# A change to a kernel

A Trainium2 kernel in raw Bass. Each change is traced through the code before it is run; then its result is given, and at the end why.

## The inputs

From the reference program:

~~~python
kernel_name = 'mk_prb_d1_jaxref_r4_186c12'
_drawn_inputs = setup_inputs
def setup_inputs(seed: int=0):
    np.random.seed(seed)
    _w = jnp.asarray
    def _L0_attn_setup():
        import jax, jax.numpy as jnp
        import numpy as np
        B, N, DIM, H = (2, 512, 256, 16)
        DH = DIM // H
        SCALE = DH ** (-0.5)
        def _rotary_emb(n, d, dtype):
            inv_freq = 1.0 / 10000.0 ** (jnp.arange(0, d, 2, dtype=jnp.float32) / d)
            freqs = jnp.outer(jnp.arange(n, dtype=jnp.float32), inv_freq)
            return jnp.concatenate([freqs, freqs], axis=-1).astype(dtype)
        def _rotate_half(x):
            x1, x2 = jnp.split(x, 2, axis=-1)
            return jnp.concatenate([-x2, x1], axis=-1)
        def _apply_rotary(freqs, t):
            return t * jnp.cos(freqs) + _rotate_half(t) * jnp.sin(freqs)
        key = jax.random.key(seed)
        ks = jax.random.split(key, 4)
        x = jax.random.normal(ks[0], (B, N, DIM), dtype=jnp.float32)
        Wq = jax.random.normal(ks[1], (DIM, DIM), dtype=jnp.float32) * DIM ** (-0.5)
        Wkv = jax.random.normal(ks[2], (DIM, DIM), dtype=jnp.float32) * DIM ** (-0.5)
        Wout = jax.random.normal(ks[3], (DIM, DIM), dtype=jnp.float32) * DIM ** (-0.5)
        bout = jnp.zeros((DIM,), dtype=jnp.float32)
        return {'x': x, 'Wq': Wq, 'Wkv': Wkv, 'Wout': Wout, 'bout': bout}
    _L0_attn_in = _L0_attn_setup()
    def _L0_ffn_setup():
        import jax, jax.numpy as jnp
        import numpy as np
        DIM = 256
        HIDDEN = 768
        SCALE = 1.0 / 127.0
        def _dequant(w_int, dtype):
            return w_int.astype(dtype) * jnp.asarray(SCALE, dtype)
        key = jax.random.key(seed)
        k_x, k_g, k_u, k_d = jax.random.split(key, 4)
        x = jax.random.normal(k_x, (4, 512, DIM), dtype=jnp.float32)
        w_gate = jax.random.randint(k_g, (HIDDEN, DIM), -127, 128, dtype=jnp.int32)
        w_up = jax.random.randint(k_u, (HIDDEN, DIM), -127, 128, dtype=jnp.int32)
        w_down = jax.random.randint(k_d, (DIM, HIDDEN), -127, 128, dtype=jnp.int32)
        return {'x': x, 'w_gate': w_gate, 'w_up': w_up, 'w_down': w_down}
    _L0_ffn_in = _L0_ffn_setup()
    _d = {'L0_attn_x': _L0_attn_in['x'], 'L0_attn_Wq': _L0_attn_in['Wq'], 'L0_attn_Wkv': _L0_attn_in['Wkv'], 'L0_attn_Wout': _L0_attn_in['Wout'], 'L0_attn_bout': _L0_attn_in['bout'], 'L0_ffn_w_gate': _L0_ffn_in['w_gate'], 'L0_ffn_w_up': _L0_ffn_in['w_up'], 'L0_ffn_w_down': _L0_ffn_in['w_down']}
    _x0 = _d['L0_attn_x']
    _d['L0_attn_x'] = jax.random.normal(jax.random.fold_in(jax.random.key(seed), 1), (4, 1024, 256), dtype=_x0.dtype)
    del _x0
    return _d
def setup_inputs(seed=0):
    import zlib
    import numpy as np
    out = dict(_drawn_inputs(seed))
    spreads = {'L0_attn_bout': (0.0, 0.8)}
    factors = {'L0_attn_Wq': 8.0, 'L0_attn_Wkv': 8.0, 'L0_attn_Wout': 8.0}
    for name, (base, spread) in spreads.items():
        noise = np.random.default_rng([zlib.crc32(name.encode()), seed]).standard_normal(out[name].shape)
        drawn = base * np.exp(spread * noise) if base else spread * noise
        out[name] = jnp.asarray(drawn.astype(out[name].dtype))
    for name, factor in factors.items():
        out[name] = (out[name] * factor).astype(out[name].dtype)
    return out
~~~

## The kernel

This version passes the check below. Parts that the changes do not touch are left out, as marked.

~~~python
from contextlib import ExitStack
import numpy as np
import concourse.bass as bass
from concourse import mybir
ALU = mybir.AluOpType
ACT = mybir.ActivationFunctionType
AX = mybir.AxisListType
F32 = mybir.dt.float32
BF16 = mybir.dt.bfloat16
FP16 = mybir.dt.float16
I32 = mybir.dt.int32
P = 128
BATCH, SEQ, DIM = 4, 1024, 256
HEADS, DH = 16, 16
HIDDEN = 768
EPS = 1e-5
DEQUANT = 1.0 / 127.0
H_SCALE = 0.25
CHUNK = 512
CT = CHUNK // P
CPB = SEQ // CHUNK
BT = SEQ // P
NCHUNK = BATCH * CPB
KD = DIM // P
KH = HIDDEN // P
HG = HEADS * DH // P
HPG = P // DH
PAIRS = BATCH * HEADS // 2
PPB = HEADS // 2
RING = 4
STEPS = BT
NPART = 2
PROD = 3 * DH
MPARTS = 3
ROWS = PROD + MPARTS
HEAD_ROWS = 64
M_UNIT = (2.0 ** 15, 2.0 ** 5, 1.0)
MAXES = 2 * BT
LEAD = 11
T_AT = 6
INV_AT = 3
TILE_AT = 3
FIRST_SLOT = 2
FIRST = FIRST_SLOT * STEPS + 1
TURNS = PAIRS // RING - 1
LAG = 10
TILES_FROM = (LAG - FIRST_SLOT) // RING
LAST = FIRST_SLOT + TURNS * RING
CREDIT = 2
QH = SEQ // CHUNK
PER_STEP = 2 * QH
def build(nc, x, w_q, w_kv, w_out, b_out, w_gate, w_up, w_down, rope, ident, out):
    xt = x.rearrange("b (t p) d -> b p t d", p=P)
    out_t = out.rearrange("b (t p) d -> b p t d", p=P)
    parts_d = nc.dram_tensor("parts_d", [2, BATCH * HEADS, NPART * DH, SEQ], FP16).ap()
    o_d = nc.dram_tensor("o_d", [BATCH, HG, P, SEQ], F32).ap()
    o_heads = o_d.rearrange("b g (h d) (q n) -> (b g h) d q n", d=DH, q=QH)
    inv_d = nc.dram_tensor("inv_d", [BATCH * HEADS, SEQ], F32).ap()
    inv_groups = inv_d.rearrange("(b g h) n -> b g h n", g=HG, h=HPG)
    with ExitStack() as ctx:
        def sb(name, shape, dt):
            return ctx.enter_context(nc.sbuf_tensor(name, shape, dt))
        def sem(name):
            return ctx.enter_context(nc.semaphore(name))
        identf = sb("identf", [P, P], F32)
        identh = sb("identh", [P, P], FP16)
# ... lines 67 to 74 left out
        wo = sb("wo", [P, HG, DIM], F32)
# ... lines 76 to 79 left out
        x_all = sb("x_all", [P, BATCH * BT, DIM], F32)
# ... lines 81 to 88 left out
        def carve(words, dt, pattern=None, **dims):
            a = arena[:, used[0]:used[0] + words]
            used[0] += words
            if dt != F32:
                a = a.bitcast(dt)
            return a.rearrange(pattern, **dims) if pattern else a
# ... lines 95 to 114 left out
        negmax = [sb(f"negmax{i}", [P, QH, 2, BT], F32) for i in range(2)]
        rowmax = [sb(f"rowmax{i}", [P, 2, BT], F32) for i in range(2)]
# ... lines 117 to 119 left out
        mparts = [sb(f"mparts{i}", [P, P], FP16) for i in range(2)]
        mrows = [sb(f"mrows{i}", [MPARTS * MAXES, P], FP16) for i in range(2)]
        used[0] = 0
        probs = [carve(CHUNK, F32) for _ in range(2 * PER_STEP)]
        vstage = [carve(2 * BT * 2 * DH, F32, "p (a k n) -> p a k n", a=2, k=BT) for _ in range(2)]
        osb = [carve(CHUNK, F32) for _ in range(2)]
        sums = [carve(SEQ * 2 // P, F32) for _ in range(2)]
# ... lines 127 to 129 left out
        atile = [carve(HG * P, F32, "p (g n) -> p g n", g=HG) for _ in range(2)]
        res = [carve(DIM, F32) for _ in range(2)]
# ... lines 132 to 137 left out
        ps = ctx.enter_context(nc.psum_tensor("ps", [P, 8, CHUNK], F32))
# ... lines 139 to 180 left out
        max_done = sem("max_done")
        rowmax_done = sem("rowmax_done")
        msplit = sem("msplit")
        msplit_done = sem("msplit_done")
        mturned = sem("mturned")
        mrows_done = sem("mrows_done")
        m_in = [sem(f"m_in{i}") for i in range(RING)]
        scores_done = sem("scores_done")
        exp_done = sem("exp_done")
        v_staged = sem("v_staged")
        pv_done = sem("pv_done")
        o_copied = sem("o_copied")
# ... lines 193 to 195 left out
        tile_in = [sem(f"tile_in{i}") for i in range(2)]
        divided = sem("divided")
        wout_done = sem("wout_done")
        res_done = sem("res_done")
        res_free = [sem(f"res_free{i}") for i in range(2)]
        last_in = [sem(f"last_in{i}") for i in range(2)]
        last_divided = sem("last_divided")
# ... lines 203 to 205 left out
        def bank_proj(t):
            return ps[:, t, :]
        def bank_gate(j):
            return ps[:, (4 + 2 * j) % 8, :]
        def bank_up(j):
            return ps[:, (5 + 2 * j) % 8, :]
        def bank_x(k):
            return ps[:, k, :]
        def bank_turn(g):
            return ps[:, 2 + g, :]
        def bank_down(t):
            return ps[:, 6 + t // 2, (t % 2) * DIM:(t % 2 + 1) * DIM]
        def score_bank(s, j):
            return 4 + (4 * ((s - FIRST) % (RING * STEPS)) + j) % 3
        def bank_user_before(s, j):
            back = 1
            while True:
                n = 4 * s + j - back
                if n < 0:
                    return None
                if score_bank(n // 4, n % 4) == score_bank(s, j):
                    return back
                back += 1
        def late_tile(ls):
            at = (TILE_AT, TILE_AT + 2)
            if ls % STEPS not in at:
                return None
            n = LAST - LAG + 2 * (ls // STEPS - FIRST_SLOT) + at.index(ls % STEPS)
            return n, n % 2
        @block.sync
        def _(sp):
            def store_chunk(b, s):
                c = b * CPB + s
                for g in range(4):
                    sp.wait_ge(lo_done, 4 * c + g + 1)
                    for k in range(NPART):
                        dst = parts_d[g // HG, bass.ds((b * HG + g % HG) * HPG, HPG), k * DH:(k + 1) * DH,
                                      s * CHUNK:(s + 1) * CHUNK]
                        sp.dma_start(dst, parts[g][:, k, :]).then_inc(parts_stored[g], 16)
            def load_pair(p, ring):
                for a in range(2):
                    top = HEAD_ROWS * a
                    q = parts_d[0, bass.ds(2 * p + a, 1), :, :].rearrange("o r n -> (o r) n")
                    k = parts_d[1, bass.ds(2 * p + a, 1), :, :].rearrange("o r n -> (o r) n")
                    for tile, first, part in ((qs, 0, q[0:DH, :]), (qs, DH, q), (ks, 0, k), (ks, 2 * DH, k[0:DH, :])):
                        n = part.shape[0]
                        sp.dma_start(tile[ring][top + first:top + first + n, :], part).then_inc(stacks_in[ring], 16)
            def load_mrows(p, slot):
                sp.wait_ge(mrows_done, p + 1)
                n = MPARTS * BT
                for a in range(2):
# ... lines 257 to 259 left out
            def store_o(p, slot):
                sp.wait_ge(o_copied, p + 1)
                sp.dma_start(sums[slot % 2], osb[slot % 2][DH:DH + 32 * (PER_STEP - 1) + 1:32, :]
                             ).then_inc(o_stored[slot % 2], 16)
                for j in range(PER_STEP):
                    half, a = j // 2, j % 2
                    sp.dma_start(o_heads[bass.ds(2 * p + a, 1), :, half, :].rearrange("o d n -> (o d) n"),
                                 osb[slot % 2][32 * j:32 * j + DH, :]).then_inc(o_stored[slot % 2], 16)
            def store_inv(p, slot):
                sp.wait_ge(inv_done, p + 1)
                for half in range(QH):
                    tok = slice(half * CHUNK, (half + 1) * CHUNK)
                    sp.dma_start(inv_d[bass.ds(2 * p, 2), tok], invs[slot % 2][half * HEAD_ROWS:(half + 1) * HEAD_ROWS, :]
                                 ).then_inc(inv_stored[slot % 2], 16)
# ... lines 274 to 301 left out
            for i in range(RING):
                for a in range(2):
                    top = HEAD_ROWS * a + PROD
                    sp.dma_start(ks[i][top:top + MPARTS, :], unit_rows[:, :]).then_inc(units_in, 16)
            store_chunk(0, 0)
            with sp.Fori(0, BATCH - 1) as i:
# ... lines 308 to 317 left out
            def slot(p, j, load, rows, tiles):
                for b, t, n, k in tiles:
                    sp.wait_ge(divided, CREDIT + n - 1)
                    if n is tiles[0][2]:
                        m = (j + 1) % 2
                        sp.wait_ge(inv_stored[m], 16 * QH * ((p - 3 - m) // 2 + 1))
                    load_tile(b, t, k)
                if not isinstance(p, int) or p >= 1:
                    store_o(p - 1, j - 1)
                if load:
                    if not isinstance(p, int) or p >= 2:
                        sp.wait_ge(scores_done, PER_STEP * STEPS * (p - 1))
                    load_pair(p + 2, (j + 2) % RING)
                if not isinstance(p, int) or p >= 1:
                    store_inv(p - 1, j - 1)
                for b, t, n, k in tiles:
                    store_res(b, t, n, k)
                if rows:
                    load_mrows(p + 1, j + 1)
# ... lines 337 to 367 left out
        def _(pe):
# ... lines 369 to 420 left out
            def chunk(c, last):
                project(c)
                gate_up(c)
                if not last:
                    pe.wait_ge(hid_done, KH * c + 3)
                    turn_x(c + 1)
                turn_qk(c)
                down(c)
# ... lines 429 to 432 left out
            pe.wait_ge(wmax_done, 2)
            pe.matmul(ps[:, 7, 0:2], onesf[:, :], wmax[:, :], start=True, stop=True).then_inc(wsum_done, 1)
            pe.wait_ge(weights_ready, 4)
            chunk(0, False)
            with pe.Fori(0, BATCH - 1) as i:
                for s in (1, 2):
                    chunk(i * CPB + s, False)
            chunk(NCHUNK - 1, True)
            def turn_max(p, slot_of):
                pe.wait_ge(msplit_done, p + 1)
                pe.transpose(ps[:, 0, 0:P // 2].bitcast(FP16), mparts[slot_of % 2][:, :], identh[:, :]
                             ).then_inc(mturned, 1)
            def scores(turn, ls, half):
                s = turn * RING * STEPS + ls
                ring = (ls // STEPS) % RING
                kt = ls % STEPS
                if kt == 0 and half == 0:
                    pe.wait_ge(m_in[ring], 32 * (turn + ls // (RING * STEPS) + 1))
                back = bank_user_before(ls, 2 * half + 1)
                if back is not None:
                    pe.wait_ge(exp_done, PER_STEP * s + 2 * half + 1 - back + 1)
                for a in range(2):
                    top = HEAD_ROWS * a
                    pe.matmul(ps[:, score_bank(ls, 2 * half + a), :], ks[ring][top:top + ROWS, kt * P:(kt + 1) * P],
                              qs[ring][top:top + ROWS, half * CHUNK:(half + 1) * CHUNK], start=True, stop=True
                              ).then_inc(scores_done, 1)
            def values(s, ls, p):
                kt = ls % STEPS
                if kt == 0:
                    pe.wait_ge(v_staged, p + 1)
                    pe.wait_ge(o_copied, p)
                pe.wait_ge(exp_done, PER_STEP * (s + 1))
                for j in range(PER_STEP):
                    mm = pe.matmul(ps[32 * j:32 * j + 32, 7, :], vstage[(ls // STEPS) % 2][:, j % 2, kt, :],
                                   probs[PER_STEP * (ls % 2) + j], start=(kt == 0), stop=(kt == STEPS - 1))
                mm.then_inc(pv_done, 1)
            def maxima(turn, m, h):
                pl, kt = m // STEPS, m % STEPS
                p, ring, k = turn * RING + pl, pl % RING, 2 * kt + h
                n = MAXES * p + k
                if k == 0:
                    pe.wait_ge(stacks_in[ring], 16 * 8 * (turn + pl // RING + 1))
                if not isinstance(n, int) or n >= 2:
                    pe.wait_ge(max_done, n - 1)
                for a in range(2):
                    top = HEAD_ROWS * a
                    mm = pe.matmul(ps[:, 2 * h + a, :], qs[ring][top:top + PROD, kt * P:(kt + 1) * P],
                                   ks[ring][top:top + PROD, h * CHUNK:(h + 1) * CHUNK], start=True, stop=True)
                mm.then_inc(max_scores, 1)
            def project_tile(n, k):
                pe.wait_ge(divided, CREDIT + n + 1)
                for g in range(HG):
                    mm = pe.matmul(ps[:, 0, 0:DIM], atile[k][:, g, :], wo[:, g, :], start=(g == 0), stop=(g == HG - 1))
                mm.then_inc(wout_done, 1)
            def step(turn, ls, last_turn=False, tile=None):
                s = turn * RING * STEPS + ls
                p = turn * RING + ls // STEPS
                m = ls + LEAD
                more = not last_turn or m < RING * STEPS
                if ls % STEPS == T_AT and more_pairs(ls, last_turn):
                    even = min(2 * m - 1, MAXES * RING) if last_turn else 2 * m - 1
                    pe.wait_ge(max_done, MAXES * turn * RING + even)
                    if last_turn and m >= RING * STEPS:
                        pe.wait_ge(res_done, late_tile(ls - 1)[0] + 1)
                    turn_max(p + 1, ls // STEPS + 1)
                if tile:
                    even = min(2 * m - 1, MAXES * RING) if last_turn else 2 * m - 1
                    pe.wait_ge(max_done, MAXES * turn * RING + even)
                    if last_turn:
                        pe.wait_ge(res_done, tile[0])
                        pe.wait_ge(mrows_done, PAIRS if ls >= (RING - 1) * STEPS else min(p + 1 + (ls % STEPS > T_AT), PAIRS))
                    project_tile(*tile)
                scores(turn, ls, 0)
                if more:
                    if ls % STEPS == T_AT and more_pairs(ls, last_turn):
                        pe.wait_ge(mrows_done, p + 2)
                    if tile:
                        pe.wait_ge(res_done, tile[0] + 1)
                    maxima(turn, m, 0)
                scores(turn, ls, 1)
                if more:
                    maxima(turn, m, 1)
                if not (isinstance(s, int) and s == 0):
                    values(s - 1, ls - 1, turn * RING + (ls - 1) // STEPS)
            def more_pairs(ls, last_turn):
                return not last_turn or ls // STEPS + 1 < RING
            pe.wait_ge(units_in, 16 * 2 * RING)
            pe.wait_ge(y_done, CT * NCHUNK)
            pe.wait_ge(lo_done, 4 * NCHUNK)
            for m in range(LEAD):
                if m == T_AT + LEAD - STEPS:
                    pe.wait_ge(max_done, 2 * m - 1)
                    turn_max(0, 0)
                    pe.wait_ge(mrows_done, 1)
                for h in range(2):
                    maxima(0, m, h)
            for ls in range(FIRST):
# ... lines 530 to 532 left out
                    step(i, ls)
            with pe.Fori(0, TURNS - TILES_FROM) as i:
                for ls in range(FIRST, FIRST + RING * STEPS):
                    j = ls // STEPS - FIRST_SLOT
                    step(i + TILES_FROM, ls, tile=(i * RING + j, j % 2) if ls % STEPS == TILE_AT else None)
            for ls in range(FIRST, RING * STEPS):
                step(TURNS, ls, True, late_tile(ls))
            values(PAIRS * STEPS - 1, RING * STEPS - 1, PAIRS - 1)
            pe.wait_ge(exp_done, PER_STEP * PAIRS * STEPS)
            pe.wait_ge(o_copied, PAIRS)
            pe.wait_ge(res_done, (BATCH - 1) * BT)
            for t in range(BT):
                pe.wait_ge(last_divided, t // CT + 1)
                for g in range(HG):
                    mm = pe.matmul(ps[:, t, 0:DIM], olast[t // CT][:, g, t % CT * P:(t % CT + 1) * P], wo[:, g, :],
                                   start=(g == 0), stop=(g == HG - 1))
                mm.then_inc(wout_done, 1)
        @block.scalar
        def _(act):
            def copy_x(c):
                for k in range(KD):
                    act.wait_ge(xT_ready, KD * c + k + 1)
                    act.activation(xnT[:, k, :], bank_x(k), ACT.Copy).then_inc(xT_copied, 1)
                    act.activation(xh[:, k, :], bank_x(k), ACT.Copy).then_inc(xT_copied, 1)
            def silu(c, j):
                act.wait_ge(gate_done, KH * c + j + 1)
                act.wait_ge(hid_done, KH * c + max(j - 1, 0))
                act.activation(gact[j % 2][:, :], bank_gate(j), ACT.Silu, scale=DEQUANT).then_inc(silu_done, 1)
            def high(c, j):
                if j == 0:
# ... lines 563 to 565 left out
            def chunk(c, last):
                for j in range(KH):
                    silu(c, j)
                    if j >= 1:
                        high(c, j - 1)
                high(c, KH - 1)
                if isinstance(c, int) and c == 0:
                    roots(BT, BATCH * BT)
                if not last:
                    copy_x(c + 1)
                for g in range(4):
                    act.wait_ge(turned, 4 * c + g + 1)
                    act.wait_ge(parts_stored[g], 16 * NPART * c)
                    act.activation(parts[g][:, 0, :], bank_turn(g), ACT.Copy).then_inc(hi_done, 1)
            def roots(a, b):
                act.wait_ge(var_done, b + 1)
                act.activation(std[:, a:b], mv[:, a:b, 1], ACT.Sqrt, bias=epsb[:, 0:1]).then_inc(std_done, 1)
            roots(0, BT)
            act.wait_ge(ratio_done, 1)
            act.activation(scale[:, 0:1], ratio[:, 1:2], ACT.Sqrt, scale=4.0).then_inc(root_done, 1)
            act.wait_ge(weights_ready, 4)
            copy_x(0)
            chunk(0, False)
            with act.Fori(0, BATCH - 1) as i:
                for s in (1, 2):
                    chunk(i * CPB + s, False)
            chunk(NCHUNK - 1, True)
            def exps(turn, ls):
                s = turn * RING * STEPS + ls
                if not (isinstance(s, int) and s <= 1):
                    act.wait_ge(pv_done, s - 1)
                for j in range(PER_STEP):
                    act.wait_ge(scores_done, PER_STEP * s + j + 1)
                    act.activation(probs[PER_STEP * (ls % 2) + j], ps[:, score_bank(ls, j), :], ACT.Exp
                                   ).then_inc(exp_done, 1)
            def copy_o(p, slot, turn):
                act.wait_ge(pv_done, STEPS * (p + 1))
                if not (isinstance(p, int) and p < 2):
                    act.wait_ge(o_stored[slot % 2], 16 * (PER_STEP + 1) * (turn * (RING // 2) + slot // 2))
                act.activation(osb[slot % 2], ps[:, 7, :], ACT.Copy).then_inc(o_copied, 1)
            act.wait_ge(y_done, CT * NCHUNK)
            for g in range(4):
                act.wait_ge(parts_stored[g], 16 * NPART * NCHUNK)
            def steps(turn, first, end):
                for ls in range(first, end):
                    exps(turn, ls)
                    if ls % STEPS == 0 and ls:
                        q = ls // STEPS - 1
                        copy_o(turn * RING + q, q, turn)
            steps(0, 0, FIRST)
            with act.Fori(0, TURNS) as i:
                steps(i, FIRST, FIRST + RING * STEPS)
            steps(TURNS, FIRST, RING * STEPS)
            copy_o(PAIRS - 1, RING - 1, TURNS)
        @block.vector
        def _(dve):
            dve.memset(epsb[:, :], EPS).then_inc(var_done, 1)
            def moments(first, n):
                for t in range(first, first + n):
                    if t % CT == 0:
                        dve.wait_ge(x_in[t // CT], 16)
                    dve.bn_stats(stats[:, t, :], x_all[:, t, :]).then_inc(stats_done, 1)
                    if t > first:
                        dve.wait_ge(stats_done, t)
# ... lines 630 to 676 left out
            def chunk(turn, s, last):
                c = turn * CPB + s
                for t in range(CT):
                    rotate(c, s, t)
                    if t >= 1:
                        rotated(c, t - 1)
                rotated(c, CT - 1)
                if not last:
                    dve.wait_ge(xT_ready, KD * (c + 1))
                    normalise(turn, s + 1)
                for j in range(KH):
                    dve.wait_ge(silu_done, KH * c + j + 1)
                    dve.wait_ge(up_done, KH * c + j + 1)
                    dve.wait_ge(hh_done, KH * c + max(j - 2, 0))
                    dve.wait_ge(hl_done, KH * c + max(j - 2, 0))
                    dve.scalar_tensor_tensor(hid[j % 3][:, :], bank_up(j), DEQUANT * H_SCALE, gact[j % 2][:, :],
                                             ALU.mult, ALU.mult).then_inc(hid_done, 1)
                    if isinstance(c, int) and c == 0:
                        moments(BT + 4 * j, 4)
                if isinstance(c, int) and c == 0:
                    inverse(1, BT, BATCH * BT)
                if not last:
                    low_x(c + 1)
                for g in range(4):
                    dve.wait_ge(hi_done, 4 * c + g + 1)
                    dve.tensor_tensor(parts[g][:, 1, :], bank_turn(g), parts[g][:, 0, :], ALU.subtract
                                      ).then_inc(lo_done, 1)
                for t in range(CT):
                    dve.wait_ge(down_done, CT * c + t // 2 * 2 + 2)
                    if t == 0:
                        dve.wait_ge(biased, CT * (c + 1))
                    row = x_all[:, bass.ds(turn * BT + s * CT + t, 1), :].rearrange("p o d -> p (o d)")
                    dve.scalar_tensor_tensor(row, bank_down(t), DEQUANT / H_SCALE, row, ALU.mult, ALU.add
                                             ).then_inc(y_done, 1)
# ... lines 711 to 741 left out
            def maxima(turn, m, h):
                pl, kt = m // STEPS, m % STEPS
                k = 2 * kt + h
                p = turn * RING + pl
                n = MAXES * p + k
                dve.wait_ge(max_scores, n + 1)
                dve.tensor_reduce(negmax[pl % 2][:, h, :, kt], ps[:, 2 * h:2 * h + 2, :],
                                  AX.X, ALU.max, negate=True).then_inc(max_done, 1)
                if k == MAXES - 1:
                    if not (isinstance(p, int) and p < 2):
                        dve.wait_ge(msplit_done, p - 1)
                    dve.wait_ge(max_done, n + 1)
                    dve.tensor_tensor(rowmax[pl % 2][:, :, :], negmax[pl % 2][:, 0, :, :], negmax[pl % 2][:, 1, :, :],
                                      ALU.min).then_inc(rowmax_done, 1)
            def rows(p, slot, turn):
                dve.wait_ge(mturned, p + 1)
                if not (isinstance(p, int) and p < 2):
                    dve.wait_ge(m_in[(slot - 2) % RING], 32 * (turn + (slot - 2) // RING + 1))
                n = MPARTS * MAXES
                dve.tensor_copy(mrows[slot % 2][:, :], ps[0:n, 0, 0:P // 2].bitcast(FP16)).then_inc(mrows_done, 1)
            def invert(p, slot):
                dve.wait_ge(o_stored[slot % 2], 16 * (PER_STEP + 1) * pairs_before(p, slot))
                if not isinstance(p, int) or p >= 2:
                    dve.wait_ge(inv_stored[slot % 2], 16 * QH * (pairs_before(p, slot) - 1))
                dve.reciprocal(invs[slot % 2], sums[slot % 2]).then_inc(inv_done, 1)
            def pairs_before(p, slot):
                return (p - slot % 2) // 2 + 1
            def add_tile(n, k, row):
                dve.wait_ge(wout_done, CREDIT + n + 1)
                dve.wait_ge(res_free[k], 16 * ((n - k) // 2 + 1))
                dve.tensor_tensor(res[k], ps[:, 0, 0:DIM], x_all[:, bass.ds(row, 1), :].rearrange("p o d -> p (o d)"),
                                  ALU.add).then_inc(res_done, 1)
            def step(turn, ls, last_turn=False, tile=None):
                m = ls + LEAD
                q = ls // STEPS
                if ls % STEPS == T_AT and (not last_turn or q + 1 < RING):
                    rows(turn * RING + q + 1, q + 1, turn)
                if tile:
                    add_tile(*tile, tile[0])
                if not last_turn or m < RING * STEPS:
                    maxima(turn, m, 0)
                    maxima(turn, m, 1)
                if ls % STEPS == INV_AT and (q or not isinstance(turn, int)):
                    invert(turn * RING + q - 1, q - 1)
            for m in range(LEAD):
                if m == T_AT + LEAD - STEPS:
                    rows(0, 0, 0)
                maxima(0, m, 0)
                maxima(0, m, 1)
            for ls in range(FIRST):
                step(0, ls)
            with dve.Fori(0, TILES_FROM) as i:
                for ls in range(FIRST, FIRST + RING * STEPS):
                    step(i, ls)
            with dve.Fori(0, TURNS - TILES_FROM) as i:
                for ls in range(FIRST, FIRST + RING * STEPS):
                    j = ls // STEPS - FIRST_SLOT
                    step(i + TILES_FROM, ls, tile=(i * RING + j, j % 2) if ls % STEPS == TILE_AT else None)
            for ls in range(FIRST, RING * STEPS):
                step(TURNS, ls, True, late_tile(ls))
            invert(PAIRS - 1, PAIRS - 1)
            for k in range(CPB):
                dve.wait_ge(last_in[k], 16 * (1 + HG))
                dve.tensor_tensor(olast[k], olast[k], ilast[k], ALU.mult).then_inc(last_divided, 1)
            for t in range(BT):
                dve.wait_ge(wout_done, CREDIT + (BATCH - 1) * BT + t + 1)
                dve.tensor_tensor(rlast[:, t, :], ps[:, t, 0:DIM], x_all[:, (BATCH - 1) * BT + t, :], ALU.add
                                  ).then_inc(last_res, 1)
        @block.gpsimd
        def _(pool):
            pool.memset(onesf[:, :], 1.0).then_inc(ones_set, 1)
            for k in range(MPARTS):
                if k:
                    pool.wait_ge(units_set, k)
                pool.memset(unit_rows[0:MPARTS - k, :], M_UNIT[MPARTS - 1 - k]).then_inc(units_set, 1)
            for k, unit in enumerate((1.0 / M_UNIT[0], M_UNIT[0], 1.0 / M_UNIT[1], M_UNIT[1])):
                pool.memset(munit[:, k, :, :], unit)
# ... lines 819 to 822 left out
            def chunk(c):
                for j in range(KH):
                    pool.wait_ge(hh_done, KH * c + j + 1)
                    pool.tensor_tensor(hl[:, j, :], hid[j % 3][:, :], hh[:, j, :], ALU.subtract).then_inc(hl_done, 1)
# ... lines 827 to 837 left out
            def split_max(p, slot):
# ... lines 839 to 853 left out
                pool.wait_ge(msplit, n + 5)
                pool.tensor_tensor(mp[:, :, 2, :], mrest[:, :, :], mwhole[:, :, :], ALU.subtract).then_inc(msplit_done, 1)
            pool.wait_ge(y_done, CT * NCHUNK)
            for g in range(4):
# ... lines 858 to 865 left out
            def divide(n, k):
                pool.wait_ge(tile_in[k], 16 * (1 + HG) * ((n - k) // 2 + 1))
                pool.wait_ge(wout_done, CREDIT + n - 1)
                pool.tensor_tensor(atile[k], otile[k], itile[k], ALU.mult).then_inc(divided, 1)
            def slot(turn, j, tiles):
                for tile in tiles:
                    divide(*tile)
                q = j + 1
                p = turn * RING + q
                if isinstance(p, int) and p >= PAIRS:
                    return
                split_max(p, q)
                pool.wait_ge(pv_done, STEPS * (p - 1))
                stage_values(p, p // PPB, q, p % PPB)
            for j in range(FIRST_SLOT):
# ... lines 881 to 900 left out
def kernel(L0_attn_x, L0_attn_Wq, L0_attn_Wkv, L0_attn_Wout, L0_attn_bout,
# ... lines 902 to 918 left out
    for name, a in laid_out.items():
        a = np.ascontiguousarray(a)
        arrays[f"{name}_dram"] = a
        args.append(nc.dram_tensor(f"{name}_dram", a.shape, mybir.dt.from_np(a.dtype), kind="ExternalInput").ap())
    args.append(nc.dram_tensor("out_dram", (BATCH, SEQ, DIM), F32, kind="ExternalOutput").ap())
# ... lines 924 to 927 left out
~~~

## The check

Each version is built for the chip and then run in the instruction-level simulator with its race detector on. The run must end, and the outputs must be finite and agree with the reference within bounds. A version can fail by a data race, a semaphore race, a deadlock, NaN or inf, wrong values, a read of memory that it has not written, or a refusal by the build. The simulator fills memory that was never written with NaN and refuses most reads of bytes that still belong to an earlier tile.

## Change 1, to the kernel above

~~~diff
--- before.py
+++ after.py
@@ -36,10 +36,12 @@
 HEAD_ROWS = 64
 M_UNIT = (2.0 ** 15, 2.0 ** 5, 1.0)
 MAXES = 2 * BT
-LEAD = 11
+LEAD = 12
 T_AT = 6
-INV_AT = 3
-TILE_AT = 3
+INV_AT = 4
+COPY_O_AT = 1
+TILE_SLOTS = (4,)
+LATE_SLOTS = (3, 5)
 FIRST_SLOT = 2
 FIRST = FIRST_SLOT * STEPS + 1
 TURNS = PAIRS // RING - 1
@@ -49,6 +51,12 @@
 CREDIT = 2
 QH = SEQ // CHUNK
 PER_STEP = 2 * QH
+PBUF = 4
+TURN_INDEX = PER_STEP * T_AT + 2
+PER_PAIR = PER_STEP * STEPS + 1
+WHOLE = None
+VALUES_AT = {6: (0, WHOLE), 7: (1, 0), 8: (1, 1), 9: (2, WHOLE), 10: (3, 0), 11: (3, 1), 12: (4, WHOLE),
+             13: (5, 0), 14: (5, 1), 15: (6, 0), 16: (6, 1), 17: (7, 0), 18: (7, 1)}
 def build(nc, x, w_q, w_kv, w_out, b_out, w_gate, w_up, w_down, rope, ident, out):
     xt = x.rearrange("b (t p) d -> b p t d", p=P)
     out_t = out.rearrange("b (t p) d -> b p t d", p=P)
@@ -120,7 +128,7 @@
         mparts = [sb(f"mparts{i}", [P, P], FP16) for i in range(2)]
         mrows = [sb(f"mrows{i}", [MPARTS * MAXES, P], FP16) for i in range(2)]
         used[0] = 0
-        probs = [carve(CHUNK, F32) for _ in range(2 * PER_STEP)]
+        probs = [carve(CHUNK, F32) for _ in range(PBUF * PER_STEP)]
         vstage = [carve(2 * BT * 2 * DH, F32, "p (a k n) -> p a k n", a=2, k=BT) for _ in range(2)]
         osb = [carve(CHUNK, F32) for _ in range(2)]
         sums = [carve(SEQ * 2 // P, F32) for _ in range(2)]
@@ -196,6 +204,7 @@
         tile_in = [sem(f"tile_in{i}") for i in range(2)]
         divided = sem("divided")
         wout_done = sem("wout_done")
+        wout_copied = sem("wout_copied")
         res_done = sem("res_done")
         res_free = [sem(f"res_free{i}") for i in range(2)]
         last_in = [sem(f"last_in{i}") for i in range(2)]
@@ -215,23 +224,21 @@
             return ps[:, 2 + g, :]
         def bank_down(t):
             return ps[:, 6 + t // 2, (t % 2) * DIM:(t % 2 + 1) * DIM]
-        def score_bank(s, j):
-            return 4 + (4 * ((s - FIRST) % (RING * STEPS)) + j) % 3
-        def bank_user_before(s, j):
-            back = 1
-            while True:
-                n = 4 * s + j - back
-                if n < 0:
-                    return None
-                if score_bank(n // 4, n % 4) == score_bank(s, j):
-                    return back
-                back += 1
-        def late_tile(ls):
-            at = (TILE_AT, TILE_AT + 2)
-            if ls % STEPS not in at:
-                return None
-            n = LAST - LAG + 2 * (ls // STEPS - FIRST_SLOT) + at.index(ls % STEPS)
-            return n, n % 2
+        def ring_index(ls, j):
+            kt = ls % STEPS
+            n = PER_STEP * kt + j
+            return n + (n >= TURN_INDEX)
+        def score_bank(ls, j):
+            return 4 + ring_index(ls, j) % 3
+        turn_bank = 4 + TURN_INDEX % 3
+        def tiles_at(tiles, slot):
+            return [(n, k) for at, n, k in tiles if at == slot]
+        def loop_tiles(i, ls):
+            j = (ls - 1) // STEPS - FIRST_SLOT
+            return [(at, i * RING + j, j % 2) for at in TILE_SLOTS]
+        def late_tiles(ls):
+            n = LAST - LAG + 2 * (ls // STEPS - FIRST_SLOT)
+            return [(at, n + i, i) for i, at in enumerate(LATE_SLOTS)]
         @block.sync
         def _(sp):
             def store_chunk(b, s):
@@ -322,12 +329,12 @@
                         m = (j + 1) % 2
                         sp.wait_ge(inv_stored[m], 16 * QH * ((p - 3 - m) // 2 + 1))
                     load_tile(b, t, k)
-                if not isinstance(p, int) or p >= 1:
-                    store_o(p - 1, j - 1)
                 if load:
                     if not isinstance(p, int) or p >= 2:
                         sp.wait_ge(scores_done, PER_STEP * STEPS * (p - 1))
                     load_pair(p + 2, (j + 2) % RING)
+                if not isinstance(p, int) or p >= 1:
+                    store_o(p - 1, j - 1)
                 if not isinstance(p, int) or p >= 1:
                     store_inv(p - 1, j - 1)
                 for b, t, n, k in tiles:
@@ -438,34 +445,45 @@
                 for s in (1, 2):
                     chunk(i * CPB + s, False)
             chunk(NCHUNK - 1, True)
-            def turn_max(p, slot_of):
+            def turn_max(p, slot_of, before=None):
                 pe.wait_ge(msplit_done, p + 1)
-                pe.transpose(ps[:, 0, 0:P // 2].bitcast(FP16), mparts[slot_of % 2][:, :], identh[:, :]
+                if before is not None:
+                    pe.wait_ge(exp_done, before)
+                pe.transpose(ps[:, turn_bank, 0:P // 2].bitcast(FP16), mparts[slot_of % 2][:, :], identh[:, :]
                              ).then_inc(mturned, 1)
-            def scores(turn, ls, half):
-                s = turn * RING * STEPS + ls
+            def scores(turn, ls, half, turned_here=True):
+                p = turn * RING + ls // STEPS
                 ring = (ls // STEPS) % RING
                 kt = ls % STEPS
                 if kt == 0 and half == 0:
                     pe.wait_ge(m_in[ring], 32 * (turn + ls // (RING * STEPS) + 1))
-                back = bank_user_before(ls, 2 * half + 1)
-                if back is not None:
-                    pe.wait_ge(exp_done, PER_STEP * s + 2 * half + 1 - back + 1)
+                last = ring_index(ls, 2 * half + 1) - 3
+                if turned_here and TURN_INDEX in (last - 1, last):
+                    pe.wait_ge(mrows_done, p + 2)
+                tiles = last + 1 - (last >= TURN_INDEX)
+                if not isinstance(turn, int) or turn or ls // STEPS or tiles > 0:
+                    pe.wait_ge(exp_done, PER_STEP * STEPS * p + tiles)
                 for a in range(2):
                     top = HEAD_ROWS * a
                     pe.matmul(ps[:, score_bank(ls, 2 * half + a), :], ks[ring][top:top + ROWS, kt * P:(kt + 1) * P],
                               qs[ring][top:top + ROWS, half * CHUNK:(half + 1) * CHUNK], start=True, stop=True
                               ).then_inc(scores_done, 1)
-            def values(s, ls, p):
-                kt = ls % STEPS
+            def values(p, pl, kt, part, tiles):
                 if kt == 0:
                     pe.wait_ge(v_staged, p + 1)
                     pe.wait_ge(o_copied, p)
-                pe.wait_ge(exp_done, PER_STEP * (s + 1))
+                    if tiles:
+                        pe.wait_ge(wout_copied, tiles[-1][1] + 1)
+                if part in (WHOLE, 0):
+                    pe.wait_ge(exp_done, PER_STEP * (STEPS * p + kt + 1))
+                cols = slice(0, CHUNK) if part is WHOLE else slice(part * CHUNK // 2, (part + 1) * CHUNK // 2)
+                last = part in (WHOLE, 1)
                 for j in range(PER_STEP):
-                    mm = pe.matmul(ps[32 * j:32 * j + 32, 7, :], vstage[(ls // STEPS) % 2][:, j % 2, kt, :],
-                                   probs[PER_STEP * (ls % 2) + j], start=(kt == 0), stop=(kt == STEPS - 1))
-                mm.then_inc(pv_done, 1)
+                    mm = pe.matmul(ps[32 * j:32 * j + 32, 7, cols], vstage[pl % 2][:, j % 2, kt, :],
+                                   probs[PER_STEP * (kt % PBUF) + j][:, cols], start=(kt == 0),
+                                   stop=(kt == STEPS - 1 and last))
+                if last:
+                    mm.then_inc(pv_done, 1)
             def maxima(turn, m, h):
                 pl, kt = m // STEPS, m % STEPS
                 p, ring, k = turn * RING + pl, pl % RING, 2 * kt + h
@@ -479,51 +497,38 @@
                     mm = pe.matmul(ps[:, 2 * h + a, :], qs[ring][top:top + PROD, kt * P:(kt + 1) * P],
                                    ks[ring][top:top + PROD, h * CHUNK:(h + 1) * CHUNK], start=True, stop=True)
                 mm.then_inc(max_scores, 1)
-            def project_tile(n, k):
+            def project_tile(p, n, k, first):
+                pe.wait_ge(o_copied, p)
+                if not first:
+                    pe.wait_ge(wout_copied, n)
                 pe.wait_ge(divided, CREDIT + n + 1)
                 for g in range(HG):
-                    mm = pe.matmul(ps[:, 0, 0:DIM], atile[k][:, g, :], wo[:, g, :], start=(g == 0), stop=(g == HG - 1))
+                    mm = pe.matmul(ps[:, 7, 0:DIM], atile[k][:, g, :], wo[:, g, :], start=(g == 0), stop=(g == HG - 1))
                 mm.then_inc(wout_done, 1)
-            def step(turn, ls, last_turn=False, tile=None):
-                s = turn * RING * STEPS + ls
-                p = turn * RING + ls // STEPS
+            def step(turn, ls, last_turn=False, tiles=()):
+                pl = ls // STEPS
+                p = turn * RING + pl
                 m = ls + LEAD
                 more = not last_turn or m < RING * STEPS
-                if ls % STEPS == T_AT and more_pairs(ls, last_turn):
-                    even = min(2 * m - 1, MAXES * RING) if last_turn else 2 * m - 1
-                    pe.wait_ge(max_done, MAXES * turn * RING + even)
-                    if last_turn and m >= RING * STEPS:
-                        pe.wait_ge(res_done, late_tile(ls - 1)[0] + 1)
-                    turn_max(p + 1, ls // STEPS + 1)
-                if tile:
-                    even = min(2 * m - 1, MAXES * RING) if last_turn else 2 * m - 1
-                    pe.wait_ge(max_done, MAXES * turn * RING + even)
-                    if last_turn:
-                        pe.wait_ge(res_done, tile[0])
-                        pe.wait_ge(mrows_done, PAIRS if ls >= (RING - 1) * STEPS else min(p + 1 + (ls % STEPS > T_AT), PAIRS))
-                    project_tile(*tile)
-                scores(turn, ls, 0)
-                if more:
-                    if ls % STEPS == T_AT and more_pairs(ls, last_turn):
-                        pe.wait_ge(mrows_done, p + 2)
-                    if tile:
-                        pe.wait_ge(res_done, tile[0] + 1)
-                    maxima(turn, m, 0)
-                scores(turn, ls, 1)
-                if more:
-                    maxima(turn, m, 1)
-                if not (isinstance(s, int) and s == 0):
-                    values(s - 1, ls - 1, turn * RING + (ls - 1) // STEPS)
-            def more_pairs(ls, last_turn):
-                return not last_turn or ls // STEPS + 1 < RING
+                for half in range(2):
+                    slot = 2 * (ls % STEPS) + half
+                    scores(turn, ls, half, not last_turn or pl + 1 < RING)
+                    if slot + 2 * STEPS in VALUES_AT and not (isinstance(p, int) and p == 0):
+                        values(p - 1, pl - 1, *VALUES_AT[slot + 2 * STEPS], ())
+                    for i, (n, k) in enumerate(tiles_at(tiles, slot)):
+                        project_tile(p, n, k, slot == tiles[0][0])
+                    if slot in VALUES_AT:
+                        values(p, pl, *VALUES_AT[slot], tiles)
+                    if slot == 2 * T_AT and (not last_turn or pl + 1 < RING):
+                        turn_max(p + 1, pl + 1, PER_STEP * (STEPS * p + T_AT))
+                    if more:
+                        maxima(turn, m, half)
             pe.wait_ge(units_in, 16 * 2 * RING)
             pe.wait_ge(y_done, CT * NCHUNK)
             pe.wait_ge(lo_done, 4 * NCHUNK)
             for m in range(LEAD):
                 if m == T_AT + LEAD - STEPS:
-                    pe.wait_ge(max_done, 2 * m - 1)
                     turn_max(0, 0)
-                    pe.wait_ge(mrows_done, 1)
                 for h in range(2):
                     maxima(0, m, h)
             for ls in range(FIRST):
@@ -533,14 +538,14 @@
                     step(i, ls)
             with pe.Fori(0, TURNS - TILES_FROM) as i:
                 for ls in range(FIRST, FIRST + RING * STEPS):
-                    j = ls // STEPS - FIRST_SLOT
-                    step(i + TILES_FROM, ls, tile=(i * RING + j, j % 2) if ls % STEPS == TILE_AT else None)
+                    step(i + TILES_FROM, ls, tiles=loop_tiles(i, ls))
             for ls in range(FIRST, RING * STEPS):
-                step(TURNS, ls, True, late_tile(ls))
-            values(PAIRS * STEPS - 1, RING * STEPS - 1, PAIRS - 1)
+                step(TURNS, ls, True, late_tiles(ls))
+            for slot in range(2 * STEPS, 2 * STEPS + 3):
+                values(PAIRS - 1, RING - 1, *VALUES_AT[slot], ())
             pe.wait_ge(exp_done, PER_STEP * PAIRS * STEPS)
             pe.wait_ge(o_copied, PAIRS)
-            pe.wait_ge(res_done, (BATCH - 1) * BT)
+            pe.wait_ge(wout_copied, (BATCH - 1) * BT)
             for t in range(BT):
                 pe.wait_ge(last_divided, t // CT + 1)
                 for g in range(HG):
@@ -590,32 +595,54 @@
                 for s in (1, 2):
                     chunk(i * CPB + s, False)
             chunk(NCHUNK - 1, True)
-            def exps(turn, ls):
+            def exps(turn, ls, tiles, last_turn):
+                p = turn * RING + ls // STEPS
+                kt = ls % STEPS
                 s = turn * RING * STEPS + ls
-                if not (isinstance(s, int) and s <= 1):
-                    act.wait_ge(pv_done, s - 1)
                 for j in range(PER_STEP):
+                    if j == 0 and not (isinstance(s, int) and s < PBUF):
+                        act.wait_ge(pv_done, s - PBUF + 1)
                     act.wait_ge(scores_done, PER_STEP * s + j + 1)
-                    act.activation(probs[PER_STEP * (ls % 2) + j], ps[:, score_bank(ls, j), :], ACT.Exp
+                    act.activation(probs[PER_STEP * (kt % PBUF) + j], ps[:, score_bank(ls, j), :], ACT.Exp
                                    ).then_inc(exp_done, 1)
+                    if j == 1 and kt == COPY_O_AT and not (isinstance(p, int) and p == 0):
+                        copy_o(p - 1, ls // STEPS - 1, turn)
+                    if j == 1 and kt == T_AT and (not last_turn or ls // STEPS + 1 < RING):
+                        rows(p + 1, ls // STEPS + 1, turn)
+                    for at, n, k in tiles:
+                        after = (PER_STEP * (at // 2) + 2) if at == TILE_SLOTS[0] else (PER_STEP * (at // 2 + 1))
+                        if PER_STEP * kt + j == after:
+                            copy_tile(n, k)
             def copy_o(p, slot, turn):
                 act.wait_ge(pv_done, STEPS * (p + 1))
                 if not (isinstance(p, int) and p < 2):
                     act.wait_ge(o_stored[slot % 2], 16 * (PER_STEP + 1) * (turn * (RING // 2) + slot // 2))
                 act.activation(osb[slot % 2], ps[:, 7, :], ACT.Copy).then_inc(o_copied, 1)
+            def rows(p, slot, turn):
+                act.wait_ge(mturned, p + 1)
+                if not (isinstance(p, int) and p < 2):
+                    act.wait_ge(m_in[(slot - 2) % RING], 32 * (turn + (slot - 2) // RING + 1))
+                n = MPARTS * MAXES
+                act.activation(mrows[slot % 2][:, :], ps[0:n, turn_bank, 0:P // 2].bitcast(FP16), ACT.Copy
+                               ).then_inc(mrows_done, 1)
+            def copy_tile(n, k):
+                act.wait_ge(wout_done, CREDIT + n + 1)
+                act.wait_ge(res_free[k], 16 * ((n - k) // 2 + 1))
+                act.activation(res[k], ps[:, 7, 0:DIM], ACT.Copy).then_inc(wout_copied, 1)
             act.wait_ge(y_done, CT * NCHUNK)
             for g in range(4):
                 act.wait_ge(parts_stored[g], 16 * NPART * NCHUNK)
-            def steps(turn, first, end):
-                for ls in range(first, end):
-                    exps(turn, ls)
-                    if ls % STEPS == 0 and ls:
-                        q = ls // STEPS - 1
-                        copy_o(turn * RING + q, q, turn)
-            steps(0, 0, FIRST)
-            with act.Fori(0, TURNS) as i:
-                steps(i, FIRST, FIRST + RING * STEPS)
-            steps(TURNS, FIRST, RING * STEPS)
+            rows(0, 0, 0)
+            for ls in range(FIRST):
+                exps(0, ls, (), False)
+            with act.Fori(0, TILES_FROM) as i:
+                for ls in range(FIRST, FIRST + RING * STEPS):
+                    exps(i, ls, (), False)
+            with act.Fori(0, TURNS - TILES_FROM) as i:
+                for ls in range(FIRST, FIRST + RING * STEPS):
+                    exps(i + TILES_FROM, ls, loop_tiles(i, ls), False)
+            for ls in range(FIRST, RING * STEPS):
+                exps(TURNS, ls, late_tiles(ls), True)
             copy_o(PAIRS - 1, RING - 1, TURNS)
         @block.vector
         def _(dve):
@@ -747,18 +774,14 @@
                 dve.wait_ge(max_scores, n + 1)
                 dve.tensor_reduce(negmax[pl % 2][:, h, :, kt], ps[:, 2 * h:2 * h + 2, :],
                                   AX.X, ALU.max, negate=True).then_inc(max_done, 1)
-                if k == MAXES - 1:
-                    if not (isinstance(p, int) and p < 2):
-                        dve.wait_ge(msplit_done, p - 1)
-                    dve.wait_ge(max_done, n + 1)
-                    dve.tensor_tensor(rowmax[pl % 2][:, :, :], negmax[pl % 2][:, 0, :, :], negmax[pl % 2][:, 1, :, :],
-                                      ALU.min).then_inc(rowmax_done, 1)
-            def rows(p, slot, turn):
-                dve.wait_ge(mturned, p + 1)
+                if k == 0 and not (isinstance(p, int) and p == 0):
+                    combine(p - 1, pl - 1)
+            def combine(p, pl):
                 if not (isinstance(p, int) and p < 2):
-                    dve.wait_ge(m_in[(slot - 2) % RING], 32 * (turn + (slot - 2) // RING + 1))
-                n = MPARTS * MAXES
-                dve.tensor_copy(mrows[slot % 2][:, :], ps[0:n, 0, 0:P // 2].bitcast(FP16)).then_inc(mrows_done, 1)
+                    dve.wait_ge(msplit_done, p - 1)
+                dve.wait_ge(max_done, MAXES * (p + 1))
+                dve.tensor_tensor(rowmax[pl % 2][:, :, :], negmax[pl % 2][:, 0, :, :], negmax[pl % 2][:, 1, :, :],
+                                  ALU.min).then_inc(rowmax_done, 1)
             def invert(p, slot):
                 dve.wait_ge(o_stored[slot % 2], 16 * (PER_STEP + 1) * pairs_before(p, slot))
                 if not isinstance(p, int) or p >= 2:
@@ -766,39 +789,26 @@
                 dve.reciprocal(invs[slot % 2], sums[slot % 2]).then_inc(inv_done, 1)
             def pairs_before(p, slot):
                 return (p - slot % 2) // 2 + 1
-            def add_tile(n, k, row):
-                dve.wait_ge(wout_done, CREDIT + n + 1)
-                dve.wait_ge(res_free[k], 16 * ((n - k) // 2 + 1))
-                dve.tensor_tensor(res[k], ps[:, 0, 0:DIM], x_all[:, bass.ds(row, 1), :].rearrange("p o d -> p (o d)"),
-                                  ALU.add).then_inc(res_done, 1)
-            def step(turn, ls, last_turn=False, tile=None):
+            def step(turn, ls, last_turn=False):
                 m = ls + LEAD
                 q = ls // STEPS
-                if ls % STEPS == T_AT and (not last_turn or q + 1 < RING):
-                    rows(turn * RING + q + 1, q + 1, turn)
-                if tile:
-                    add_tile(*tile, tile[0])
                 if not last_turn or m < RING * STEPS:
                     maxima(turn, m, 0)
                     maxima(turn, m, 1)
+                if last_turn and m == RING * STEPS:
+                    combine(PAIRS - 1, RING - 1)
                 if ls % STEPS == INV_AT and (q or not isinstance(turn, int)):
                     invert(turn * RING + q - 1, q - 1)
             for m in range(LEAD):
-                if m == T_AT + LEAD - STEPS:
-                    rows(0, 0, 0)
                 maxima(0, m, 0)
                 maxima(0, m, 1)
             for ls in range(FIRST):
                 step(0, ls)
-            with dve.Fori(0, TILES_FROM) as i:
+            with dve.Fori(0, TURNS) as i:
                 for ls in range(FIRST, FIRST + RING * STEPS):
                     step(i, ls)
-            with dve.Fori(0, TURNS - TILES_FROM) as i:
-                for ls in range(FIRST, FIRST + RING * STEPS):
-                    j = ls // STEPS - FIRST_SLOT
-                    step(i + TILES_FROM, ls, tile=(i * RING + j, j % 2) if ls % STEPS == TILE_AT else None)
             for ls in range(FIRST, RING * STEPS):
-                step(TURNS, ls, True, late_tile(ls))
+                step(TURNS, ls, True)
             invert(PAIRS - 1, PAIRS - 1)
             for k in range(CPB):
                 dve.wait_ge(last_in[k], 16 * (1 + HG))
@@ -867,9 +877,15 @@
                 pool.wait_ge(tile_in[k], 16 * (1 + HG) * ((n - k) // 2 + 1))
                 pool.wait_ge(wout_done, CREDIT + n - 1)
                 pool.tensor_tensor(atile[k], otile[k], itile[k], ALU.mult).then_inc(divided, 1)
+            def add_tile(n, k, row):
+                pool.wait_ge(wout_copied, n + 1)
+                pool.tensor_tensor(res[k], res[k], x_all[:, bass.ds(row, 1), :].rearrange("p o d -> p (o d)"), ALU.add
+                                   ).then_inc(res_done, 1)
             def slot(turn, j, tiles):
                 for tile in tiles:
                     divide(*tile)
+                for tile in tiles:
+                    add_tile(*tile, tile[0])
                 q = j + 1
                 p = turn * RING + q
                 if isinstance(p, int) and p >= PAIRS:
~~~

### Trace

1. Hunks in order.
- Constants: `LEAD` 12, `INV_AT` 4, `PBUF` 4, `TURN_INDEX` 4*6+2 = 26, the `VALUES_AT` schedule, tile slots 4 and (3, 5).
- Arena: `probs` grows from 8 to 16 carvings, +16 KiB per partition. New semaphore `wout_copied`.
- `score_bank` restarts for each pair on banks 4..6, with ring index 26 reserved for the transpose.
- sync: `store_o` moves behind `load_pair`.
- PE: the transpose moves from bank 0 to bank 6, the tile projection from bank 0 to bank 7; `values` is delayed and split by columns; many waits go.
- ACT: `rows`, `copy_tile` and an earlier `copy_o` move inside `exps`.
- DVE: `rows` and `add_tile` leave; `combine` runs after the next pair's first reduce.
- Pool: `add_tile` arrives, in place on `res`.

2. Score ring. A pair has 32 tiles and one reserved place, 33 indices, and 33 % 3 = 0, so banks continue across pairs. Slot 0 has indices 0, 1; `last` = -2, `tiles` = -1, so the wait is `exp_done` ≥ 32p-1, covering tile 30 at index 31. Index -1, tile 31, used bank 6; index 2 in slot 1 is its next user, and slot 1 waits 32p+1. Slot 13 has indices 27, 28, `last` 25, 26 tiles: right. Slot 14 has 29, 30, `last` 27, 27 tiles, plus `mrows_done` p+2 because 26 is in (26, 27). Slot 15 waits 29 tiles, with index 29 being tile 28. At p = 0 the first waits are skipped while `tiles` ≤ 0, when nothing earlier is in the ring.

3. Transpose in bank 6. Its previous user is index 23 = tile 23, and `turn_max` waits `exp_done` 32p+24. Its reader is ACT's `rows`, and slot 14 waits for that. The prologue dropped `pe.wait_ge(mrows_done, 1)`: does bank 6 race in slot 1? `scores(0, 0, 0)` first waits `m_in[0]` ≥ 32, and `load_mrows` starts with `sp.wait_ge(mrows_done, p + 1)`, so the read of bank 6 is ordered ahead. In the last pair no transpose runs and `turned_here` is false. ACT may read 2-byte PSUM elements (the Trainium skill's PSUM page limits only writes to 4-byte dtypes); the output is SBUF.

4. `values` order. Slots 6..18 name kt 0..7, with 16..18 being slots 0..2 of the next pair. kt 0 is WHOLE with start; every half has start false. By the Trainium skill's PSUM page, start clears the written-bits of a bank in the written quadrants only; each j has its own quadrant, and the whole first write covers both halves. Later halves add. Only the second half of kt 7 carries stop, which that page says has no observable effect. `pv_done` rises once per step, by the last matmul; TensorE matmuls finish in program order, so the first half is included.

5. `probs` reuse. Index kt % 4 equals s % 4 because 8 % 4 = 0. ACT waits `pv_done` ≥ s-3, so step s-4 is consumed. Cycle? Exp step 5 needs kt 1, finished in slot 8; PE first needs tile 20 in slot 11. Exp step 7 needs kt 3 at slot 11; `values` kt 7 asks for it in slot 17. The next pair's step 3 needs kt 7, slot 2, and PE asks for tile 12 only in slot 7. `values` kt 5 in slot 13 needs tile 23, whose scores were in slot 11. No cycle.

6. Bank 7. kt 7 ends in slot 2; `copy_o` sits in ACT after tile 5, whose scores precede that value work in slot 2. Slot 3 needs only five exponentials. Loop tile: slot 4 projects after `o_copied` p; ACT copies after tile 10, whose scores are issued in slot 5; `values` kt 0 in slot 6 waits `wout_copied` n+1. Its own scores in slot 6 need eleven exponentials, which are ahead of the copy on ACT. Late tiles: slot 3 is copied after tile 8, slot 5 waits `wout_copied` n, and its copy follows tile 12, whose scores precede kt 0 in slot 6. All closed by waits.

7. Tile numbers. `TURNS` = 7, `TILES_FROM` = 2, five trips of four tiles are 0..19; late gives 20, 21 at pair 30 and 22, 23 at pair 31. ls 18 gives (17)//8 - 2 = 0; ls 42 gives j = 3. ACT and PE use the same helper. `wout_copied` ends at 24, as PE's last wait asks.

8. `res`: ACT waits `res_free`, writes, and increments `wout_copied`; Pool waits n+1, adds in SBUF, and increments `res_done`. Pool has waited `y_done` 32, so `x_all` is final. Divide 21 precedes add 20 but waits for its own tile's load and, of `wout_done`, only for tile 19's, so no circle.

9. Lead 12. DVE runs `combine(0)` at m = 8 and PE turns pair 0 at m = 10. In a loop, `combine(p+1)` is at ls % 8 = 4; PE issues that maximum in slot 8, the turn is in slot 12. `rowmax` reuse keeps `msplit_done` p-1; `negmax` of that parity is next written a whole pair later, behind a `max_scores` wait whose matmuls had waited for `max_done` of reduces issued after the combine. The last turn has m = 29..31, then ls 20 runs `combine(31)`, and the turn of pair 31 is at ls 22.

10. Does the moved DMA order wedge? Maxima at ls 4 need `load_pair(p+2)`, now issued before `store_o(p-1)`. `invert` follows those maxima and needs `store_o`, which needs `copy_o` at tile 5. `store_inv` comes afterwards, then `load_mrows(p+1)`, which needs `rows` at tile 25. None depends on a later sync instruction.

11. Counts in `copy_o`: ls 9 gives pair 0, loop ls 17, 25, 33, 41 give 1..4 of the turn, last turn 29, 30, then 31. `o_stored` waits 80*(2*turn + slot//2), the earlier pairs of that parity. `rows` runs at ls 6, 14, 22, 30, 38, 46; its `m_in` target for slot 6 is 32*(turn+2) on ring 0, which is pair p-2.

12. Removed waits on `max_done` and `res_done` guarded bank 0, now used only by maxima until the end. The final projections into banks 0..3 follow all exponentials, which follow pair 31's `m_in`, hence its combine and every reduce. Banks 4..7 are guarded by `exp_done`, `o_copied` and `wout_copied`.

13. Space: the arena's declaration and several carvings are left out, so its total cannot be formed; nothing printed shows an overrun. The old phase's contents are fenced by ACT's waits on `y_done` and `parts_stored` before the first write to `probs`. Remaining uses of removed names cannot be checked in left-out lines.

14. Weighing: no fault follows from the printed lines. The riskiest access is bank 7 shared by the projection and the accumulation; `pe.wait_ge(wout_copied, tiles[-1][1] + 1)` and `pe.wait_ge(o_copied, p)` close it. The unseen arena size is the main remaining doubt. The forecast is a pass.

Verdict before the run: it passes the check (chance of passing: 80 in 100).

### Result

The version passed the check. It also gave the right result on a Trainium2 chip.

## Why change 1 passed

A near version deadlocked:

~~~text
DeadlockException: Deadlock detected!
simulate(): machine quiescent with 9 timeline(s) still parked — deadlock:
  The program has branches, so an instruction said to be still to come may never run.
  Core 0: PE is stuck at I-4670 (EventSemaphore, just before kernel.py:468): mrows_done (Sem160) is 32 and must be >= 33. Everything found on this core that adds to it has run; ACT I-6777 (Activation, kernel.py:626) is the last in program order.
[cut]
~~~

From that version to this one:

~~~diff
--- before.py
+++ after.py
@@ -452,5 +452,5 @@
                 pe.transpose(ps[:, turn_bank, 0:P // 2].bitcast(FP16), mparts[slot_of % 2][:, :], identh[:, :]
                              ).then_inc(mturned, 1)
-            def scores(turn, ls, half):
+            def scores(turn, ls, half, turned_here=True):
                 p = turn * RING + ls // STEPS
                 ring = (ls // STEPS) % RING
@@ -459,5 +459,5 @@
                     pe.wait_ge(m_in[ring], 32 * (turn + ls // (RING * STEPS) + 1))
                 last = ring_index(ls, 2 * half + 1) - 3
-                if TURN_INDEX in (last - 1, last):
+                if turned_here and TURN_INDEX in (last - 1, last):
                     pe.wait_ge(mrows_done, p + 2)
                 tiles = last + 1 - (last >= TURN_INDEX)
@@ -513,5 +513,5 @@
                 for half in range(2):
                     slot = 2 * (ls % STEPS) + half
-                    scores(turn, ls, half)
+                    scores(turn, ls, half, not last_turn or pl + 1 < RING)
                     if slot + 2 * STEPS in VALUES_AT and not (isinstance(p, int) and p == 0):
                         values(p - 1, pl - 1, *VALUES_AT[slot + 2 * STEPS], ())
~~~

The easiest place to break is the reserved place in the score ring. `TURN_INDEX` is 26, so only slot 14 of a pair has it in `(last - 1, last)`: `last` is 30 - 3 = 27. There PE runs `pe.wait_ge(mrows_done, p + 2)`, so that the scores do not overwrite bank 6 before ACT's `rows` has read the transpose.

That wait is meetable only where a next pair is transposed. `mrows_done` rises once in `rows(0, 0, 0)` and once for each of pairs 1 to 31, hence 32 in all. Pair 31 would ask for 31 + 2 = 33. `turned_here`, given as `not last_turn or pl + 1 < RING`, drops the wait there by the same condition that suppresses `turn_max` and `rows`. Bank 6 then has no transpose to protect, and `exp_done` still guards its scores.

The near version waited without that condition. Its message shows exactly this: PE stuck, `mrows_done` "is 32 and must be >= 33", with everything found that adds to it already run. The rule comes from the code's counts and the message: a wait must not ask for more than its increments reach.

The other risk, bank 7, is held by `o_copied` before the projection and `wout_copied` before the next accumulation starts.

The trace in hindsight. The forecast was right. Step 3 decided it: "In the last pair no transpose runs and `turned_here` is false". It did not carry the count through to 32 against 33, but it named the exemption that matters. Steps 2, 5 and 6 recount correctly, including 27 for `last` in slot 14 and the eleven exponentials in slot 6.

Step 1's "an earlier `copy_o`" is wrong if it is read as order on ACT: the old code ran it after tile 3 of the next pair (`ls % STEPS == 0`, behind all four exponentials), and the new code runs it after tile 5, so it is later. Steps 6 and 10 use the right place.

Step 13 rested on left-out lines, since the arena's size is not printed. Step 10 has a part that does too, because `store_res` lies among the sync instructions and its body is not printed. The pass settles the arena doubt for the build and shows no wedge in the simulator; the reported correct chip run supports the same on the chip.

To carry over. When a wait for the next item's transpose is added to a pipelined loop, compute its target for the last item and compare it with the total of the increments. The wait needs the same end condition as the instructions that increment it, or a target held to the total of their increments.
